# A change to a kernel

A Trainium2 kernel in raw Bass. Each change is traced through the code before it is run; then its result is given, and at the end why.

## The inputs

The reference program's inputs, by name, type and shape:

~~~text
x: float32 [32, 112, 512]
ctx_2048: float32 [32, 375, 512]
mask_Bx1xSxS2_ff0: float32 [32, 1, 112, 375]
L0_xattn_Wq: float32 [512, 512]
L0_xattn_bq: float32 [512]
L0_xattn_Wk: float32 [512, 128]
L0_xattn_bk: float32 [128]
L0_xattn_Wv: float32 [512, 128]
L0_xattn_bv: float32 [128]
L0_xattn_Wo: float32 [512, 512]
L0_xattn_bo: float32 [512]
L0_xattn_gamma: float32 [512]
L0_xattn_beta: float32 [512]
L1_xattn_Wq: float32 [512, 512]
L1_xattn_bq: float32 [512]
L1_xattn_Wk: float32 [512, 128]
L1_xattn_bk: float32 [128]
L1_xattn_Wv: float32 [512, 128]
L1_xattn_bv: float32 [128]
L1_xattn_Wo: float32 [512, 512]
L1_xattn_bo: float32 [512]
L1_xattn_gamma: float32 [512]
L1_xattn_beta: float32 [512]
~~~

## The kernel

This version passes the check below. Parts that the changes do not touch are left out, as marked.

~~~python
import concourse.bass as bass
from concourse import mybir
from contextlib import ExitStack
F32 = mybir.dt.float32
BF16 = mybir.dt.bfloat16
U32 = mybir.dt.uint32
I32 = mybir.dt.int32
ALU = mybir.AluOpType
ACT = mybir.ActivationFunctionType
AX_X = mybir.AxisListType.X
B, S, S2, D = 32, 112, 375, 512
NH, NKV, HD = 32, 8, 16
NG = NH // NKV
LAYERS = 2
PAR = 2
P = 128
DC = D // P
KC = 3
KCS = S2 // KC
GL = NG * S
SCALE = float(HD) ** -0.5
EPS = 1e-6
LOWEST = -3.0e38
UNITS = LAYERS * B // PAR
PER = B // PAR
TERMS = [(0, 0), (0, 1), (1, 0), (1, 1), (0, 2), (2, 0)]
NT = len(TERMS)
KT = NT * HD
PARTS = 3
KM = KT + PARTS
MLOADS = 4
MROW = B * S * S2 // (MLOADS * KCS)
BLOADS = 4
BROW = B * S * S2 // (BLOADS * P)
assert MROW * MLOADS * KCS == B * S * S2 == BROW * BLOADS * P
# ... lines 36 to 46 stand in the diff
    post = i - 1 + p
    proj = i + 1
    stored = i - 1
    return main, ahead, post, proj, stored
def exists(p, i):
    return tuple(0 <= n < UNITS for n in units(p, i))
def layers(p, i):
    return tuple(0 if n < PER else 1 for n in units(p, i))
def starts_layer(p, i):
    return isinstance(i, int) and (p, i) == (0, PER - 1)
def first_values(p, i):
    return isinstance(i, int) and (p, i) == (1, -1)
def first_outputs(p, i):
    return isinstance(i, int) and (p, i) == (1, 0)
def need(eng, sem, value):
    if isinstance(value, int) and value <= 0:
        return
    eng.wait_ge(sem, value)
# ... lines 65 to 67 left out
def cross_attention_two_layers(nc, xT_d, x_d, ctxT_d, mask_d, mflat_d, W, out):
    y_d = nc.dram_tensor("y_mid", (B, S, D), F32, kind="Internal").ap()
    yT_d = nc.dram_tensor("yT_mid", (B, P, DC * S), F32, kind="Internal").ap()
    mbits_d = mflat_d.rearrange("n p m -> (n p m)").rearrange("(n p m) -> n p m", n=BLOADS, p=P)
    with ExitStack() as ctx:
        def sb(name, shape, dt=F32):
            return ctx.enter_context(nc.sbuf_tensor(name, shape, dt))
        def ps(name, shape, dt=F32):
            return ctx.enter_context(nc.psum_tensor(name, shape, dt))
        def sem(name):
            return ctx.enter_context(nc.semaphore(name))
        def two(make, name, *a):
            return [make(f"{name}{n}", *a) for n in range(2)]
        wq = two(sb, "wq", [P, DC, NG, P])
        wk = two(sb, "wk", [P, DC, P])
        wv = two(sb, "wv", [P, DC, P])
        wo = two(sb, "wo", [P, NG, D])
        bq = two(sb, "bq", [P, NG])
        bqs = two(sb, "bqs", [P, NG])
        bk = two(sb, "bk", [P, 1])
        bv = two(sb, "bv", [KCS, P])
        bo = two(sb, "bo", [S, D])
        gamma = two(sb, "gamma", [S, D])
        beta = two(sb, "beta", [S, D])
        ident = sb("ident", [P, P])
        ident4 = sb("ident4", [S, NG, S])
        negident = sb("negident", [S, S], BF16)
        neghalf = sb("neghalf", [S, 1])
        zero = sb("zero", [S, 1])
        pause = sb("pause", [S, 1])
        warm = sb("warm", [1, 1])
        mcols = sb("mcols", [P, BLOADS])
        mcol = sb("mcol", [P, 1])
# ... lines 101 to 110 stand in the diff
        kr = sb("kr", [P, S2])
        kp = two(sb, "kp", [P, PARTS, S2], BF16)
        qs = two(sb, "qs", [P, NKV, GL], BF16)
        ks = two(sb, "ks", [P, NKV, S2], BF16)
        vs = two(sb, "vs", [KCS, KC, NKV, HD, 2])
        scratch = sb("scratch", [S, 2, S2])
# ... lines 117 to 121 left out
        probs = sb("probs", [P, PIECES, 2, GL])
        mbits = probs[:, :, :, :].rearrange("p a b c -> p (a b c)").bitcast(U32)
        oraw = [sb(f"oraw{h}", [P, GL]) for h in range(2)]
        oc = sb("oc", [P, GL])
        osum = sb("osum", [P, GL])
        orec = sb("orec", [P, GL])
        on = sb("on", [P, GL])
        res = sb("res", [S, D])
# ... lines 130 to 132 left out
        veps = sb("veps", [S, 1])
        rstd = sb("rstd", [S, 1])
        zg = sb("zg", [S, D])
        y = two(sb, "y", [S, D])
        yT = sb("yT", [P, DC, S])
        sc = [ps(f"sc{h}", [P, 512]) for h in range(2)]
        ms = [ps(f"ms{h}", [P, 2, 512]) for h in range(2)]
        pv = ps("pv", [P, 512])
        job = ps("job", [P, 512])
# ... lines 142 to 150 left out
        flag_col = sem("flag_col")
        flag_row = sem("flag_row")
        flag_ok = sem("flag_ok")
        ctx_in = two(sem, "ctx_in")
        mask_in = two(sem, "mask_in")
        xT_in = two(sem, "xT_in")
# ... lines 157 to 168 stand in the diff
        k_p3 = two(sem, "k_p3")
        q_p1 = two(sem, "q_p1")
        q_r = two(sem, "q_r")
        q_p2 = two(sem, "q_p2")
        q_p3 = two(sem, "q_p3")
        v_ready = two(sem, "v_ready")
        yT_ready = two(sem, "yT_ready")
        stack = [two(sem, f"stack{p}") for p in range(2)]
# ... lines 177 to 189 left out
        on_ready = two(sem, "on_ready")
        res_ready = two(sem, "res_ready")
        o_evac = two(sem, "o_evac")
        ln = two(sem, "ln")
        rs_ready = two(sem, "rs_ready")
# ... lines 195 to 197 left out
        yT_out = two(sem, "yT_out")
# ... lines 199 to 201 left out
        def _(sp):
            def count(value):
                return value if isinstance(value, int) else sp.snap(value)
            def batch(p, n, layer):
                return count(2 * n + p - B * layer)
            def load_ctx(p, n, layer):
                b, before = batch(p, n, layer), count(n)
                need(sp, v_ps[p], before)
                need(sp, k_ps[p], before)
                sp.dma_start(ctxT[p][:, :, :].rearrange("p a b -> p (a b)"), ctxT_d[b]).then_inc(ctx_in[p], 16)
            def load_mask(p, n, layer):
                b, before = batch(p, n, layer), count(2 * PIECES * n)
# ... lines 214 to 225 stand in the diff
                sp.wait_ge(sc_ps[p], half)
                need(sp, res_ready[p], before)
                need(sp, y_out[p], stored)
                src = x_d if layer == 0 else y_d
                sp.dma_start(xin[p][:, :], src[b]).then_inc(x_in[p], 16)
            def store_y(p, n, layer):
                b, made = batch(p, n, layer), count(n + 1)
                sp.wait_ge(y_ready[p], made)
                dst = y_d if layer == 0 else out
                sp.dma_start(dst[b], y[p][:, :]).then_inc(y_out[p], 16)
            def store_yT(p, n):
                b, made = batch(p, n, 0), count(n + 1)
                sp.wait_ge(yT_ready[p], made)
                sp.dma_start(yT_d[b], yT[:, :, :].rearrange("p a b -> p (a b)")).then_inc(yT_out[p], 16)
            def stack_terms(p, h, dst, src, which, of=range(PARTS)):
                for t, parts in enumerate(TERMS):
                    if parts[which] not in of:
                        continue
                    sp.dma_start(dst[HD * t:HD * t + HD, 4 * h:4 * h + 4, :].rearrange("d g n -> d (g n)"),
                                 src[64 * h:64 * h + 64, parts[which], :]).then_inc(stack[p][h], 16)
            def max_rows(p, h, value):
                sp.wait_ge(mt_evac[p], value)
                sp.dma_start(qs[p][KT:KM, 4 * h:4 * h + 4, :].rearrange("p g n -> p (g n)"), mT[:, :])\
                  .then_inc(m_rows[p][h], 16)
            def outputs(p, h, value):
                sp.wait_ge(pv_evac[p][h], value)
                sp.dma_start(osum[64 * h:64 * h + 64, :], oraw[h][1::2, :]).then_inc(sum_in[p], 16)
                sp.dma_start(oc[64 * h:64 * h + 64, :], oraw[h][0::2, :]).then_inc(o_in[p], 16)
            def slot(p, i, has, lay):
                main, ahead, post, proj, stored = units(p, i)
                m_ok, a_ok, p_ok, j_ok, s_ok = has
                o = 1 - p
                more = not isinstance(ahead, int) or 0 <= ahead + 1 < UNITS
                if j_ok:
                    keys, queries = count(proj + 1), count(2 * proj + 2)
                if m_ok:
                    outs = count(main + 1)
                    if p_ok:
                        weighted = count(2 * post + 2)
                if a_ok:
                    load_mask(o, ahead, lay[1])
                    stack_terms(o, 1, ks[o], kp[o], 1)
                if p_ok:
                    outputs(o, 1, count(post + 1))
                if a_ok:
# ... lines 271 to 302 stand in the diff
                    load_wk(1, w_in[1])
                    load_wq(1, w_in[1])
                    load_wv(1, w_in[1])
                    load_wo(1, w_in[1])
            def load_row(dst, L, key, landed):
                n = dst[L].shape[0]
                sp.dma_start(dst[L][:, :], W[L][key].to_broadcast([n, dst[L].shape[1]])).then_inc(landed, 16)
            def load_wk(L, landed):
                sp.dma_start(wk[L][:, :, :].rearrange("p a b -> p (a b)"), W[L]["Wk"]).then_inc(landed, 16)
                sp.dma_start(bk[L][:, :], W[L]["bk"]).then_inc(landed, 16)
            def load_wq(L, landed):
                sp.dma_start(wq[L][:, :, :, :].rearrange("p a b c -> p (a b c)"), W[L]["Wq"]).then_inc(landed, 16)
                sp.dma_start(bq[L][:, :], W[L]["bq"]).then_inc(landed, 16)
            def load_wv(L, landed):
                sp.dma_start(wv[L][:, :, :].rearrange("p a b -> p (a b)"), W[L]["Wv"]).then_inc(landed, 16)
                load_row(bv, L, "bv", landed)
            def load_wo(L, landed):
                sp.dma_start(wo[L][:, :, :].rearrange("p a b -> p (a b)"), W[L]["Wo"]).then_inc(landed, 16)
                load_row(bo, L, "bo", landed)
                load_row(gamma, L, "gamma", landed)
                load_row(beta, L, "beta", landed)
            load_wk(0, w_k)
# ... lines 325 to 335 stand in the diff
                sp.wait_ge(y_out[p], 16 * UNITS)
        @block.gpsimd
        def _(pool):
            nc.gpsimd.memset(ident[:, :], 0.0).then_inc(ids, 1)
            nc.gpsimd.memset(ident4[:, :, :], 0.0).then_inc(ids, 1)
            nc.gpsimd.memset(negident[:, :], 0.0).then_inc(ids, 1)
            nc.gpsimd.memset(zero[:, :], 0.0).then_inc(ids, 1)
            nc.gpsimd.memset(neghalf[:, :], -0.5).then_inc(ids, 1)
# ... lines 344 to 347 left out
            nc.gpsimd.affine_select(out=ident4[:, :, :], in_=ident4[:, :, :], compare_op=ALU.not_equal, fill=1.0,
                                    base=0, pattern=[[0, NG], [-1, S]], channel_multiplier=1).then_inc(idd, 1)
            nc.gpsimd.affine_select(out=negident[:, :], in_=negident[:, :], compare_op=ALU.not_equal, fill=-1.0,
                                    base=0, pattern=[[-1, S]], channel_multiplier=1).then_inc(idd, 1)
            def slot(p, i, has, lay):
                main, ahead, post, proj, stored = units(p, i)
                m_ok, a_ok, p_ok, j_ok, s_ok = has
# ... lines 355 to 359 left out
                def max_parts(u, h, n, before):
                    cols = mx[u][:, HH * h:HH * h + HH]
                    done = 4 * (2 * n + h)
                    pool.wait_ge(max_done[u], PAIRS * n + PAIRS // 2 * (h + 1))
                    if before is not None:
                        pool.wait_ge(mt_ps[before[0]], before[1])
                    nc.gpsimd.tensor_tensor(mp[:, 0, :], cols, zero[:, :].to_broadcast([S, HH]), ALU.add).then_inc(m_part[u], 1)
                    pool.wait_ge(m_part[u], done + 1)
                    nc.gpsimd.tensor_tensor(mr[:, :], cols, mp[:, 0, :], ALU.subtract).then_inc(m_part[u], 1)
                    pool.wait_ge(m_part[u], done + 2)
                    nc.gpsimd.tensor_tensor(mp[:, 1, :], mr[:, :], zero[:, :].to_broadcast([S, HH]), ALU.add).then_inc(m_part[u], 1)
                    pool.wait_ge(m_part[u], done + 3)
                    nc.gpsimd.tensor_tensor(mp[:, 2, :], mr[:, :], mp[:, 1, :], ALU.subtract)\
                      .then_inc(m_part[u], 1)
                def weighted(h):
                    cols = slice(GL // 2 * h, GL // 2 * (h + 1))
                    if h == 0:
# ... lines 377 to 415 stand in the diff
            def slot(p, i, has, lay):
                main, ahead, post, proj, stored = units(p, i)
                m_ok, a_ok, p_ok, j_ok, s_ok = has
                o = 1 - p
                if starts_layer(p, i):
                    act.wait_ge(w_in[1], 16 * NW[1])
                    act.wait_ge(consts, 3)
                def exp(k):
                    if not m_ok:
                        return
                    if k == 0 and p_ok:
                        act.wait_ge(pv_ps[o], 2 * post + 1)
                    if k == HALF and p_ok:
                        act.wait_ge(pv_ps[o], 2 * post + 2)
                    for j in range(2):
                        act.wait_ge(sc_ps[p], 2 * (PIECES * main + k) + j + 1)
                        nc.scalar.activation(probs[0:KCS, k, j, :], sc[j][0:KCS, 0:GL], ACT.Exp)\
                          .then_inc(exp_done[p], 1)
                def pv_out(u, h, n, before):
                    act.wait_ge(pv_ps[u], 2 * n + h + 1)
                    if before is not None:
                        need(act, sum_in[1 - u], 32 * before)
                        need(act, o_in[1 - u], 32 * before)
                    nc.scalar.copy(oraw[h][:, :], pv[:, 0:GL]).then_inc(pv_evac[u][h], 1)
                def m_out(u, h, n, before):
                    act.wait_ge(mt_ps[u], 2 * n + h + 1)
# ... lines 442 to 491 stand in the diff
                            nc.scalar.copy(qp[:, 1, cols], qr[:, cols]).then_inc(q_p2[p], 1)
            act.wait_ge(warm_set, 1)
            nc.scalar.activation(warm[:, :], warm[:, :], ACT.Exp)
            act.wait_ge(w_k, 16 * NK)
            act.wait_ge(consts, 2)
            run(act, slot)
        @block.vector
        def _(dve):
            nc.vector.memset(warm[:, :], 0.0).then_inc(warm_set, 1)
            for p in range(PAR):
                nc.vector.memset(qs[p][:, :, :].bitcast(U32), 0)
                nc.vector.memset(ks[p][:, :, :], 1.0)
                last = nc.vector.memset(vs[p][:, :, :, :, 1], 1.0)
            last.then_inc(consts, 1)
            dve.wait_ge(w_q, 16 * NQ)
            nc.vector.tensor_scalar(bqs[0][:, :], bq[0][:, :], SCALE, None, ALU.mult).then_inc(consts, 1)
# ... lines 508 to 516 left out
            def slots(masked):
                def slot(p, i, has, lay):
                    main, ahead, post, proj, stored = units(p, i)
                    m_ok, a_ok, p_ok, j_ok, s_ok = has
# ... lines 521 to 528 left out
                    def maximum(j):
                        dve.wait_ge(ms_ps[o], PAIRS * ahead + j + 1)
                        if masked:
                            nc.vector.tensor_tensor(scratch[:, :, :], ms[j % 2][0:S, :, 0:S2],
                                                    mask[o][:, :].unsqueeze(1).to_broadcast([S, 2, S2]), ALU.add)\
                              .then_inc(m_masked[o], 1)
                            dve.wait_ge(m_masked[o], PAIRS * ahead + j + 1)
                            nc.vector.tensor_reduce(mx[o][:, 2 * j:2 * j + 2], scratch[:, :, :], AX_X, ALU.max)\
                              .then_inc(max_done[o], 1)
                            dve.wait_ge(max_done[o], PAIRS * ahead + j + 1)
                        else:
                            nc.vector.tensor_reduce(mx[o][:, 2 * j:2 * j + 2], ms[j % 2][0:S, :, 0:S2], AX_X, ALU.max)\
                              .then_inc(max_done[o], 1)
# ... lines 542 to 549 left out
                    def reciprocal(n):
                        if n == 0:
                            dve.wait_ge(sum_in[o], 32 * (post + 1))
                        nc.vector.reciprocal(orec[:, S * n:S * n + S], osum[:, S * n:S * n + S])\
                          .then_inc(o_rec[o], 1)
                    def residual():
                        dve.wait_ge(o_ps[p], stored + 1)
                        dve.wait_ge(res_ready[p], stored + 1)
                        nc.vector.tensor_tensor(tsum[:, :], job[0:S, 0:D], res[:, :], ALU.add)\
                          .then_inc(o_evac[p], 1)
                    def statistics():
                        dve.wait_ge(o_evac[p], stored + 1)
                        nc.vector.bn_stats(stats[:, :], tsum[:, :]).then_inc(ln[p], 1)
                    def deviation():
                        dve.wait_ge(ln[p], 3 * stored + 1)
                        nc.vector.memset(pause[:, :], 0.0)
                        nc.vector.bn_aggr(mv[:, :], stats[:, :]).then_inc(ln[p], 1)
                        dve.wait_ge(ln[p], 3 * stored + 2)
                        nc.vector.tensor_scalar(veps[:, :], mv[:, 1:2], EPS, None, ALU.add).then_inc(ln[p], 1)
                    def centred():
                        nc.vector.scalar_tensor_tensor(out=zg[:, :], in0=tsum[:, :], scalar=mv[:, 0:1], in1=gamma[lay[4]][:, :],
                                                       op0=ALU.subtract, op1=ALU.mult).then_inc(zg_ready[p], 1)
                    def result_rows():
                        dve.wait_ge(rs_ready[p], stored + 1)
                        dve.wait_ge(zg_ready[p], stored + 1)
                        need(dve, y_out[p], 16 * stored)
                        if not isinstance(stored, int) or 0 < stored <= PER:
                            need(dve, t_ps[p], stored if lay[4] == 0 else PER)
                        nc.vector.scalar_tensor_tensor(out=y[p][:, :], in0=zg[:, :], scalar=rstd[:, 0:1], in1=beta[lay[4]][:, :],
                                                       op0=ALU.mult, op1=ALU.add).then_inc(y_ready[p], 1)
                    for k in range(PIECES):
                        if k == 0 and a_ok and masked:
# ... lines 582 to 607 stand in the diff
            with dve.If(any_mask == 0):
                run(dve, slots(False))
            with dve.Else():
                run(dve, slots(True))
        @block.tensor
        def _(pe):
            def slots(masked):
                def slot(p, i, has, lay):
                    main, ahead, post, proj, stored = units(p, i)
                    m_ok, a_ok, p_ok, j_ok, s_ok = has
# ... lines 618 to 624 left out
                    job_free = [(o_evac[p], stored + 1) if s_ok else (mt_evac[p], 2 * main + 1) if m_ok else None]
                    def take_job_bank():
                        if job_free[0] is not None:
                            pe.wait_ge(*job_free[0])
                    def scores(k):
                        chunk, groups = piece(k)
                        if k == 0 or k == HALF:
                            pe.wait_ge(m_rows[p][k // HALF], 16 * (main + 1))
                        rows = slice(KCS * chunk, KCS * chunk + KCS)
                        for j, g in enumerate(groups):
# ... lines 635 to 638 left out
                            last = nc.tensor.matmul(sc[j][0:KCS, 0:GL], ks[p][0:KM, g, rows], qs[p][0:KM, g, :],
                                                    start=True, stop=not masked)
                            if masked:
                                last = nc.tensor.matmul(sc[j][0:KCS, 0:GL], mask[p][:, rows],
# ... lines 643 to 645 left out
                    def maximum(j):
                        if j % (PAIRS // 2) == 0:
                            pe.wait_ge(stack[o][2 * j // PAIRS], 16 * NSTACK * (ahead + 1))
                        if j >= 2:
                            pe.wait_ge(max_done[o], PAIRS * ahead + j - 1)
                        elif m_ok:
                            pe.wait_ge(max_done[p], PAIRS * main + PAIRS - 1 + j)
                        for n in range(2):
                            g, c = (2 * j + n) // NG, (2 * j + n) % NG
                            last = nc.tensor.matmul(ms[j % 2][0:S, n, 0:S2], qs[o][0:KT, g, S * c:S * c + S], ks[o][0:KT, g, :],
                                                    start=True, stop=True)
                        last.then_inc(ms_ps[o], 1)
                    def values(u, h, n):
# ... lines 659 to 668 left out
                        for chunk in range(KC):
                            pe.wait_ge(exp_done[u], 2 * (PIECES * n + HALF * h + 2 * chunk + 2))
                            for j in range(4):
                                last = nc.tensor.matmul(pv[32 * j:32 * j + 32, 0:GL],
# ... lines 673 to 675 left out
                        last.then_inc(pv_ps[u], 1)
# ... lines 677 to 682 left out
                    def project_values(chunks):
                        if 0 in chunks:
                            take_job_bank()
                        for c in chunks:
                            for t in range(DC):
                                last = nc.tensor.matmul(job[0:KCS, P * c:P * c + P], ctxT[o][:, t, KCS * c:KCS * c + KCS],
                                                        wv[lay[1]][:, t, :], start=(t == 0), stop=(t == DC - 1))
                        if KC - 1 in chunks:
                            last.then_inc(v_ps[o], 1)
                            job_free[0] = (v_ready[o], ahead + 1)
                    def project_keys(chunks):
                        if 0 in chunks:
                            if p_ok:
                                pe.wait_ge(pv_evac[o][1], post + 1)
                            pe.wait_ge(ctx_in[p], 16 * (proj + 1))
                        for t in chunks:
                            last = nc.tensor.matmul(pv[:, 0:S2], wk[lay[3]][:, t, :], ctxT[p][:, t, :],
# ... lines 700 to 717 stand in the diff
                        elif p_ok:
                            pe.wait_ge(pv_evac[o][1], post + 1)
                        pe.wait_ge(y_ready[p], stored + 1)
                        for t in range(DC):
# ... lines 722 to 769 stand in the diff
            pe.wait_ge(w_k, 16 * NK)
            pe.wait_ge(w_q, 16 * NQ)
            slots(False)(*FIRST, exists(*FIRST), layers(*FIRST))
            pe.wait_ge(idd, 3)
            pe.wait_ge(flag_col, BLOADS + 1)
# ... lines 775 to 777 left out
            with pe.If(any_mask == 0):
                run(pe, slots(False), after=FIRST)
            with pe.Else():
                run(pe, slots(True), after=FIRST)
FIRST = (0, -1)
def run(eng, slot, after=None):
    def at(i):
# ... lines 785 to 837 left out
~~~

## The check

Each version is built for the chip and then run in the instruction-level simulator with its race detector on. The run must end, and the outputs must be finite and agree with the reference within bounds. A version can fail by a data race, a semaphore race, a deadlock, NaN or inf, wrong values, a read of memory that it has not written, or a refusal by the build. The simulator fills memory that was never written with NaN and refuses most reads of bytes that still belong to an earlier tile. The race detector takes semaphore waits and drains, with what follows from them, as order. Queue order serves between TensorE's matmuls and transposes, except in the row-tile case below; on another engine it does not order a compute instruction's write after an earlier compute instruction's read, whatever the distance. It also counts as data races, when nothing orders them, two engines on one PSUM bank and 32-partition quadrant, reads included; two matmuls from different row tiles of one tiling mode into one bank and quadrant; and two Pool instructions in which different Q7 cores both read or both write the same 16 partitions, the cores being counted from each operand's start partition. A wait on an engine's compute instruction covers its earlier compute instructions. Most reads of SBUF or PSUM bytes last written under another tensor's name are refused, padding included.

## Change 1, to the kernel above

~~~diff
--- before.py
+++ after.py
@@ -36,11 +36,25 @@
 PIECES = 12
 HALF = PIECES // 2
 PAIRS = NH // 2
-PAIRS_AT = [2, 2, 1, 2, 0, 1, 1, 1, 2, 2, 1, 1]
-PAIR0 = [sum(PAIRS_AT[:k]) for k in range(PIECES + 1)]
+PAIRS_AT = [[1, 1, 1, 1, 1, 1, 1, 2, 1, 2, 2, 2],[1, 1, 1, 1, 2, 1, 1, 1, 2, 2, 2, 1]]
+PAIR0 = [[sum(at[:k]) for k in range(PIECES + 1)] for at in PAIRS_AT]
 HH = NH // 2
 NSTACK = 2 * NT
-assert KCS * KC == S2 and PAIR0[-1] == PAIRS and KM <= P and PAIR0[7] >= PAIRS // 2
+LATE_HEADS_AT = [{}, {0: (2,), 1: (3,)}]
+HEADS_AT = [{10: (0,), 11: (1,)}, {8: (0,), 9: (1,), 10: (2,), 11: (3,)}]
+KEYS_AT = [{2: (0,), 3: (1, 2), 4: (3,)}, {2: (0, 1), 3: (2, 3)}]
+VALUES_AT = [{1: (0, 1), 2: (2,)}, {4: (0, 1), 5: (2,)}]
+QUERIES_AT = [{4: (0,), 5: (1,), 6: (2,), 7: (3,)}, {}]
+COLUMNS_AT = [(9, 3), (7, 2)]
+TURNED_AT = [6, 6]
+FIRST_HALF_AT = [8, 7]
+QUERY_PARTS_AT = [7, 4]
+RESIDUAL_AT = [0, 1]
+ROWS_AT = [4, 3]
+RECIPROCALS_AT = [4, 4]
+KEYS_END = [max(at) for at in KEYS_AT]
+VALUES_END = [max(at) for at in VALUES_AT]
+assert KCS * KC == S2 and KM <= P and all(at[-1] == PAIRS and at[n[0]] >= PAIRS // 2 for at, n in zip(PAIR0, COLUMNS_AT))
 def units(p, i):
     main = i
     ahead = i + p
@@ -101,10 +115,10 @@
         mrow = sb("mrow", [1, 2])
         mflag = sb("mflag", [1, 1], I32)
         ctxT = two(sb, "ctxT", [P, DC, S2])
-        xT = two(sb, "xT", [P, DC, S])
+        xT = sb("xT", [P, DC, PAR, S])
         xin = two(sb, "xin", [S, D])
         mask = two(sb, "mask", [S, S2])
-        qf = sb("qf", [P, GL])
+        qf = sb("qf", [P, PAR, GL])
         qr = sb("qr", [P, GL])
         qp = sb("qp", [P, PARTS, GL], BF16)
         kf = sb("kf", [P, S2])
@@ -157,12 +171,12 @@
         x_in = two(sem, "x_in")
         k_ps = two(sem, "k_ps")
         v_ps = two(sem, "v_ps")
-        q_ps = two(sem, "q_ps")
+        q_ps = sem("q_ps")
         o_ps = two(sem, "o_ps")
         t_ps = two(sem, "t_ps")
         mt_ps = two(sem, "mt_ps")
         k_evac = two(sem, "k_evac")
-        q_evac = two(sem, "q_evac")
+        q_evac = sem("q_evac")
         k_p1 = two(sem, "k_p1")
         k_r = two(sem, "k_r")
         k_p2 = two(sem, "k_p2")
@@ -214,12 +228,12 @@
                 need(sp, sc_ps[p], before)
                 sp.dma_start(mask[p][:, :], mask_d[b]).then_inc(mask_in[p], 16)
             def load_xT(p, n, layer):
-                b, before = batch(p, n, layer), count(n)
+                b, before = batch(p, n, layer), count(NG * n)
                 turned = count(16 * (n - PER) + 16) if layer == 1 else 0
-                need(sp, q_ps[p], before)
+                need(sp, q_ps, before)
                 need(sp, yT_out[p], turned)
                 src = xT_d if layer == 0 else yT_d
-                sp.dma_start(xT[p][:, :, :].rearrange("p a b -> p (a b)"), src[b]).then_inc(xT_in[p], 16)
+                sp.dma_start(xT[:, :, p, :], src[b].rearrange("p (a b) -> p a b", a=DC)).then_inc(xT_in[p], 16)
             def load_x(p, n, layer):
                 b, before, half = batch(p, n, layer), count(n), count(2 * (PIECES * n + HALF))
                 stored = count(16 * (n - PER) + 16) if layer == 1 else 0
@@ -271,32 +285,44 @@
                     stack_terms(o, 1, qs[o], qp, 0)
                 if m_ok:
                     max_rows(p, 1, count(2 * main + 2))
+                turned = stored if p == 1 else stored - 1
+                if not isinstance(turned, int) and lay[4] == 0 or isinstance(turned, int) and 0 <= turned < PER:
+                    store_yT(o, turned)
                 if s_ok:
                     store_y(p, stored, lay[4])
-                if more and not (isinstance(ahead, int) and ahead + 1 == 0):
-                    after = lay[3] if not isinstance(ahead, int) else 0 if ahead + 1 < PER else 1
-                    load_ctx(o, ahead + 1, after)
-                    load_xT(o, ahead + 1, after)
+                if p == 1 and (not isinstance(proj, int) or 0 < proj + 1 < UNITS):
+                    after = lay[3] if not isinstance(proj, int) else 0 if proj + 1 < PER else 1
+                    for u in range(PAR):
+                        load_xT(u, proj + 1, after)
+                if more and p == 0 and not (isinstance(ahead, int) and ahead + 1 == 0):
+                    load_ctx(o, ahead + 1, lay[3] if not isinstance(ahead, int) else 0 if ahead + 1 < PER else 1)
                 if m_ok:
                     load_x(p, main, lay[0])
                 if j_ok:
                     sp.wait_ge(k_p3[p], keys)
                     stack_terms(p, 0, ks[p], kp[p], 1)
+                if more and p == 1 and not (isinstance(ahead, int) and ahead + 1 == 0):
+                    load_ctx(o, ahead + 1, lay[3] if not isinstance(ahead, int) else 0 if ahead + 1 < PER else 1)
+                if j_ok:
                     sp.wait_ge(q_p1[p], queries)
                     stack_terms(p, 0, qs[p], qp, 0, of=(0,))
+                    if p == 1:
+                        sp.wait_ge(q_p2[p], queries)
+                        stack_terms(p, 0, qs[p], qp, 0, of=(1,))
+                if a_ok and p == 1:
+                    max_rows(o, 0, count(2 * ahead + 1))
                 if m_ok:
                     if p_ok:
                         sp.wait_ge(on_ready[o], weighted)
                     outputs(p, 0, outs)
-                if a_ok:
+                if a_ok and p == 0:
                     max_rows(o, 0, count(2 * ahead + 1))
                 if j_ok:
-                    sp.wait_ge(q_p2[p], queries)
-                    stack_terms(p, 0, qs[p], qp, 0, of=(1,))
+                    if p == 0:
+                        sp.wait_ge(q_p2[p], queries)
+                        stack_terms(p, 0, qs[p], qp, 0, of=(1,))
                     sp.wait_ge(q_p3[p], queries)
                     stack_terms(p, 0, qs[p], qp, 0, of=(2,))
-                if s_ok and lay[4] == 0:
-                    store_yT(p, stored)
                 if isinstance(i, int) and (p, i) == FIRST:
                     load_wo(0, w_in[0])
                 if isinstance(i, int) and (p, i) == (1, 1):
@@ -325,11 +351,11 @@
             load_ctx(0, 0, 0)
             load_wq(0, w_q)
             load_xT(0, 0, 0)
+            load_xT(1, 0, 0)
             for n in range(BLOADS):
                 sp.dma_start(mbits[:, BROW * n:BROW * (n + 1)], mbits_d[n]).then_inc(mf_in[n], 16)
             load_wv(0, w_v)
             load_ctx(1, 0, 0)
-            load_xT(1, 0, 0)
             sp.wait_ge(consts, 1)
             run(sp, slot)
             for p in range(PAR):
@@ -377,39 +403,67 @@
                         pool.wait_ge(o_in[o], 32 * (post + 1))
                     pool.wait_ge(o_rec[o], 4 * post + 2 * h + 2)
                     nc.gpsimd.tensor_tensor(on[:, cols], oc[:, cols], orec[:, cols], ALU.mult).then_inc(on_ready[o], 1)
-                if m_ok:
-                    max_parts(p, 1, main, (p, 2 * main + 1))
-                if s_ok:
-                    pool.wait_ge(ln[p], 3 * (stored + 1))
-                    nc.gpsimd.tensor_tensor(rstd[:, :], veps[:, :], neghalf[:, :], ALU.pow).then_inc(rs_ready[p], 1)
-                if p_ok:
-                    pool.wait_ge(x_in[o], 16 * (post + 1))
-                    if s_ok:
-                        pool.wait_ge(o_evac[p], stored + 1)
-                    nc.gpsimd.tensor_tensor(res[:, :], xin[o][:, :], bo[lay[2]][:, :], ALU.add).then_inc(res_ready[o], 1)
-                if j_ok:
+                def key_parts():
                     pool.wait_ge(k_p1[p], proj + 1)
                     nc.gpsimd.tensor_tensor(kr[:, :], kf[:, :], kp[p][:, 0, :], ALU.subtract).then_inc(k_r[p], 1)
                     pool.wait_ge(k_p2[p], proj + 1)
                     nc.gpsimd.tensor_tensor(kp[p][:, 2, :], kr[:, :], kp[p][:, 1, :], ALU.subtract).then_inc(k_p3[p], 1)
-                if p_ok:
-                    weighted(0)
-                if a_ok:
-                    max_parts(o, 0, ahead, (p, 2 * main + 2) if m_ok else None)
-                if j_ok:
+                def query_rests():
                     for h in range(2):
                         cols = slice(GL // 2 * h, GL // 2 * (h + 1))
                         pool.wait_ge(q_p1[p], 2 * proj + h + 1)
-                        nc.gpsimd.tensor_tensor(qr[:, cols], qf[:, cols], qp[:, 0, cols], ALU.subtract)\
+                        nc.gpsimd.tensor_tensor(qr[:, cols], qf[:, p, cols], qp[:, 0, cols], ALU.subtract)\
                           .then_inc(q_r[p], 1)
-                if p_ok:
-                    weighted(1)
-                if j_ok:
+                def query_parts():
                     for h in range(2):
                         cols = slice(GL // 2 * h, GL // 2 * (h + 1))
                         pool.wait_ge(q_p2[p], 2 * proj + h + 1)
                         nc.gpsimd.tensor_tensor(qp[:, 2, cols], qr[:, cols], qp[:, 1, cols], ALU.subtract)\
                           .then_inc(q_p3[p], 1)
+                def deviations():
+                    pool.wait_ge(ln[p], 3 * (stored + 1))
+                    nc.gpsimd.tensor_tensor(rstd[:, :], veps[:, :], neghalf[:, :], ALU.pow).then_inc(rs_ready[p], 1)
+                def residual_rows():
+                    pool.wait_ge(x_in[o], 16 * (post + 1))
+                    if s_ok:
+                        pool.wait_ge(o_evac[p], stored + 1)
+                    nc.gpsimd.tensor_tensor(res[:, :], xin[o][:, :], bo[lay[2]][:, :], ALU.add).then_inc(res_ready[o], 1)
+                if m_ok:
+                    max_parts(p, 1, main, (p, 2 * main + 1))
+                if p == 0:
+                    if s_ok:
+                        deviations()
+                    if p_ok:
+                        residual_rows()
+                    if j_ok:
+                        key_parts()
+                    if p_ok:
+                        weighted(0)
+                    if a_ok:
+                        max_parts(o, 0, ahead, (p, 2 * main + 2) if m_ok else None)
+                    if j_ok:
+                        query_rests()
+                    if p_ok:
+                        weighted(1)
+                    if j_ok:
+                        query_parts()
+                else:
+                    if s_ok:
+                        deviations()
+                    if j_ok:
+                        key_parts()
+                    if p_ok:
+                        residual_rows()
+                    if j_ok:
+                        query_rests()
+                    if p_ok:
+                        weighted(0)
+                    if a_ok:
+                        max_parts(o, 0, ahead, (p, 2 * main + 2) if m_ok else None)
+                    if j_ok:
+                        query_parts()
+                    if p_ok:
+                        weighted(1)
             run(pool, slot)
         @block.scalar
         def _(act):
@@ -442,50 +496,61 @@
                     if before is not None:
                         need(act, m_rows[before[0]][1 - h], 16 * before[1])
                     nc.scalar.copy(mT[:, :], job[0:PARTS * HH, 0:S]).then_inc(mt_evac[u], 1)
+                def k_out():
+                    act.wait_ge(k_ps[p], proj + 1)
+                    if a_ok:
+                        act.wait_ge(k_r[o], ahead + 1)
+                    if m_ok:
+                        act.wait_ge(stack[p][0], 16 * NSTACK * (main + 1))
+                        act.wait_ge(stack[p][1], 16 * NSTACK * (main + 1))
+                    nc.scalar.activation(kf[:, :], pv[:, 0:S2], ACT.Identity, bias=bk[lay[3]][:, 0:1])\
+                      .then_inc(k_evac[p], 1)
+                    act.wait_ge(k_evac[p], proj + 1)
+                    nc.scalar.copy(kp[p][:, 0, :], kf[:, :]).then_inc(k_p1[p], 1)
+                def q_out(heads):
+                    act.wait_ge(q_ps, NG * proj + heads[-1] + 1)
+                    if heads[0] == 0:
+                        for u in range(PAR):
+                            need(act, q_r[u], 2 * proj)
+                    for c in heads:
+                        nc.scalar.activation(qf[:, :, S * c:S * c + S],
+                                             job[:, PAR * S * (c % 2):PAR * S * (c % 2 + 1)].rearrange("p (u l) -> p u l", u=PAR),
+                                             ACT.Identity, bias=bqs[lay[3]][:, c:c + 1], scale=SCALE).then_inc(q_evac, 1)
+                def rows_out():
+                    act.wait_ge(t_ps[p], stored + 1)
+                    if not isinstance(stored, int) or 2 * stored + p > 0:
+                        need(act, yT_out[o], 16 * (stored + p))
+                    nc.scalar.copy(yT[:, :, :].rearrange("p a b -> p (a b)"), pv[:, 0:GL])\
+                      .then_inc(yT_ready[p], 1)
                 for k in range(PIECES):
                     exp(k)
                     if k == 0 and p_ok:
                         pv_out(o, 1, post, post + o)
-                    if k == 4 and j_ok:
-                        act.wait_ge(k_ps[p], proj + 1)
-                        if a_ok:
-                            act.wait_ge(k_r[o], ahead + 1)
-                        if m_ok:
-                            act.wait_ge(stack[p][0], 16 * NSTACK * (main + 1))
-                            act.wait_ge(stack[p][1], 16 * NSTACK * (main + 1))
-                        nc.scalar.activation(kf[:, :], pv[:, 0:S2], ACT.Identity, bias=bk[lay[3]][:, 0:1])\
-                          .then_inc(k_evac[p], 1)
-                        act.wait_ge(k_evac[p], proj + 1)
-                        nc.scalar.copy(kp[p][:, 0, :], kf[:, :]).then_inc(k_p1[p], 1)
-                    if k == 3 and m_ok:
-                        m_out(p, 1, main, (p, main + 1))
-                    if k == 5 and j_ok:
+                    if k == KEYS_END[p] + 1 and j_ok:
                         act.wait_ge(k_r[p], proj + 1)
                         nc.scalar.copy(kp[p][:, 1, :], kr[:, :]).then_inc(k_p2[p], 1)
-                    if k == 6 and s_ok and lay[4] == 0:
-                        act.wait_ge(t_ps[p], stored + 1)
-                        if not isinstance(stored, int) or 2 * stored + p > 0:
-                            need(act, yT_out[o], 16 * (stored + p))
-                        nc.scalar.copy(yT[:, :, :].rearrange("p a b -> p (a b)"), pv[:, 0:GL])\
-                          .then_inc(yT_ready[p], 1)
-                    if k == 6 and j_ok:
-                        act.wait_ge(q_ps[p], proj + 1)
+                    if k == COLUMNS_AT[p][1] and m_ok:
+                        m_out(p, 1, main, (p, main + 1))
+                    if k == KEYS_END[p] and j_ok:
+                        k_out()
+                    if k == TURNED_AT[p] and s_ok and lay[4] == 0:
+                        rows_out()
+                    if k in QUERIES_AT[p] and j_ok:
+                        q_out(QUERIES_AT[p][k])
+                    if k == QUERY_PARTS_AT[p] and j_ok:
                         if a_ok:
                             act.wait_ge(q_r[o], 2 * (ahead + 1))
                             act.wait_ge(stack[o][0], 16 * NSTACK * (ahead + 1))
                             act.wait_ge(stack[o][1], 16 * NSTACK * (ahead + 1))
-                        for c in range(NG):
-                            nc.scalar.activation(qf[:, S * c:S * c + S], job[:, S * c:S * c + S], ACT.Identity,
-                                                 bias=bqs[lay[3]][:, c:c + 1], scale=SCALE).then_inc(q_evac[p], 1)
                         for h in range(2):
                             cols = slice(GL // 2 * h, GL // 2 * (h + 1))
-                            act.wait_ge(q_evac[p], NG * proj + 2 * h + 2)
-                            nc.scalar.copy(qp[:, 0, cols], qf[:, cols]).then_inc(q_p1[p], 1)
-                    if k == 7 and m_ok:
+                            act.wait_ge(q_evac, NG * proj + 2 * h + 2)
+                            nc.scalar.copy(qp[:, 0, cols], qf[:, p, cols]).then_inc(q_p1[p], 1)
+                    if k == FIRST_HALF_AT[p] and m_ok:
                         pv_out(p, 0, main, main + p if p_ok else None)
-                    if k == 7 and a_ok:
+                    if k == COLUMNS_AT[p][0] and a_ok:
                         m_out(o, 0, ahead, (p, main + 1) if m_ok else None)
-                    if k == 8 and j_ok:
+                    if k == QUERY_PARTS_AT[p] + 2 and j_ok:
                         for h in range(2):
                             cols = slice(GL // 2 * h, GL // 2 * (h + 1))
                             act.wait_ge(q_r[p], 2 * proj + h + 1)
@@ -582,26 +647,20 @@
                             dve.wait_ge(mask_in[o], 16 * (ahead + 1))
                         if k == 7 and a_ok and not masked:
                             dve.wait_ge(mask_in[o], 16 * (ahead + 1))
-                        for step in range(max(PAIRS_AT[k], 1)):
-                            if a_ok and step < PAIRS_AT[k]:
-                                maximum(PAIR0[k] + step)
-                            if k == 0 and step == 0 and s_ok:
+                        for step in range(max(PAIRS_AT[p][k], 1)):
+                            if a_ok and step < PAIRS_AT[p][k]:
+                                maximum(PAIR0[p][k] + step)
+                            if k == RESIDUAL_AT[p] and step == 0 and s_ok:
                                 residual()
                                 statistics()
                                 deviation()
-                            if k == 2 and step == 0 and a_ok:
+                            if k == VALUES_END[p] and step == 0 and a_ok:
                                 values()
-                            if k == 4 and s_ok:
+                            if k == ROWS_AT[p] and step == 0 and s_ok:
                                 centred()
                                 result_rows()
-                            if k == 4 and p_ok:
-                                reciprocal(0)
-                            if k == 5 and p_ok:
-                                reciprocal(1)
-                            if k == 6 and p_ok:
-                                reciprocal(2)
-                            if k == 7 and p_ok:
-                                reciprocal(3)
+                            if step == 0 and 0 <= k - RECIPROCALS_AT[p] < NG and p_ok:
+                                reciprocal(k - RECIPROCALS_AT[p])
                 return slot
             dve.wait_ge(flag_ok, 2)
             any_mask = dve.value_load(mflag[0:1, 0:1], min_val=0, max_val=1)
@@ -700,18 +759,18 @@
                                                     start=(t == 0), stop=(t == DC - 1))
                         if DC - 1 in chunks:
                             last.then_inc(k_ps[p], 1)
-                    def project_outputs(heads):
+                    def project_outputs(u, n, layer, heads):
                         if 0 in heads:
                             take_job_bank()
-                            pe.wait_ge(on_ready[o], 2 * post + 1)
+                            pe.wait_ge(on_ready[u], 2 * n + 1)
                         if 2 in heads:
-                            pe.wait_ge(on_ready[o], 2 * post + 2)
+                            pe.wait_ge(on_ready[u], 2 * n + 2)
                         for c in heads:
-                            last = nc.tensor.matmul(job[0:S, 0:D], on[:, S * c:S * c + S], wo[lay[2]][:, c, :],
+                            last = nc.tensor.matmul(job[0:S, 0:D], on[:, S * c:S * c + S], wo[layer][:, c, :],
                                                     start=(c == 0), stop=(c == NG - 1))
                         if NG - 1 in heads:
-                            last.then_inc(o_ps[o], 1)
-                            job_free[0] = (o_evac[o], post + 1)
+                            last.then_inc(o_ps[u], 1)
+                            job_free[0] = (o_evac[u], n + 1)
                     def transpose_rows():
                         if j_ok:
                             pe.wait_ge(k_evac[p], proj + 1)
@@ -722,48 +781,47 @@
                             last = nc.tensor.transpose(pv[:, S * t:S * t + S], y[p][:, P * t:P * t + P], ident[0:S, 0:S])
                         last.then_inc(t_ps[p], 1)
                     def project_queries(heads):
+                        if heads[0] % 2 == 0:
+                            take_job_bank()
                         if 0 in heads:
-                            take_job_bank()
-                            pe.wait_ge(xT_in[p], 16 * (proj + 1))
+                            for u in range(PAR):
+                                pe.wait_ge(xT_in[u], 16 * (proj + 1))
                         for c in heads:
                             for t in range(DC):
-                                last = nc.tensor.matmul(job[:, S * c:S * c + S], wq[lay[3]][:, t, c, :], xT[p][:, t, :],
+                                last = nc.tensor.matmul(job[:, PAR * S * (c % 2):PAR * S * (c % 2 + 1)], wq[lay[3]][:, t, c, :],
+                                                        xT[:, t, :, :].rearrange("p u l -> p (u l)"),
                                                         start=(t == 0), stop=(t == DC - 1))
-                        if NG - 1 in heads:
-                            last.then_inc(q_ps[p], 1)
-                            job_free[0] = (q_evac[p], NG * (proj + 1))
+                        last.then_inc(q_ps, len(heads))
+                        job_free[0] = (q_evac, NG * proj + heads[-1] + 1)
                     for k in range(PIECES):
-                        pairs = iter(range(PAIR0[k], PAIR0[k + 1]) if a_ok else ())
+                        pairs = iter(range(PAIR0[p][k], PAIR0[p][k + 1]) if a_ok else ())
                         def next_maximum():
                             for j in [j for _, j in zip(range(1), pairs)]:
                                 maximum(j)
                         if m_ok:
                             scores(k)
-                        next_maximum()
+                        if k > 0 or p == 0:
+                            next_maximum()
+                        if k in LATE_HEADS_AT[p] and s_ok:
+                            project_outputs(p, stored, lay[4], LATE_HEADS_AT[p][k])
                         if k == 0 and p_ok:
                             values(o, 1, post)
-                        if k == 1 and a_ok:
-                            project_values((0, 1))
-                        if k == 2 and a_ok:
-                            project_values((2,))
-                        if k == 3 and j_ok:
-                            project_keys((0,))
-                        if k == 3 and m_ok:
+                        if k in KEYS_AT[p] and j_ok:
+                            project_keys(KEYS_AT[p][k])
+                        if k == COLUMNS_AT[p][1] and m_ok:
                             max_columns(p, 1, main)
-                        if k == 4 and j_ok:
-                            project_keys((1, 2, 3))
-                        if k == 5 and j_ok:
-                            project_queries((0, 1))
-                        if k == 6 and s_ok and lay[4] == 0:
+                        if k in VALUES_AT[p] and a_ok:
+                            project_values(VALUES_AT[p][k])
+                        if k == TURNED_AT[p] and s_ok and lay[4] == 0:
                             transpose_rows()
-                        if k == 6 and j_ok:
-                            project_queries((2, 3))
-                        if k == 7 and m_ok:
+                        if k in QUERIES_AT[p] and j_ok:
+                            project_queries(QUERIES_AT[p][k])
+                        if k == FIRST_HALF_AT[p] and m_ok:
                             values(p, 0, main)
-                        if k == 7 and a_ok:
+                        if k == COLUMNS_AT[p][0] and a_ok:
                             max_columns(o, 0, ahead)
-                        if k >= 8 and p_ok:
-                            project_outputs((k - 8,))
+                        if k in HEADS_AT[p] and p_ok:
+                            project_outputs(o, post, lay[2], HEADS_AT[p][k])
                         next_maximum()
                 return slot
             pe.wait_ge(idd, 3)
~~~

### Trace

1. Hunks in order.
- Constants: `PAIRS_AT`, `PAIR0` and the placement tables become per-parity.
- Buffers: `xT` becomes one [P, DC, PAR, S] tile and `qf` becomes [P, PAR, GL] (1792 bytes more per partition). `q_ps` and `q_evac` become single semaphores.
- SP: `load_xT` is regated on `q_ps >= NG * n`. `store_yT` moves to the next slot. The `load_xT` calls for both parities move to p == 1. `load_ctx` and `max_rows` are reordered, and the preamble loads xT[1] earlier.
- Pool: bodies become functions, with a different order for p == 1. `qr` reads `qf[:, p, cols]`.
- ACT: new `k_out`, `q_out` and `rows_out`. `q_out` drains the `job` bank one head at a time.
- DVE: placements move to the tables.
- PE: `project_outputs` gains late heads. `project_queries` does both parities per head, one head per piece, into `job` columns 0:224 or 224:448.

2. Pair tables. Row 0 is seven ones, then 2, 1, 2, 2, 2, a sum of 16. Row 1 is 1,1,1,1,2,1,1,1,2,2,2,1, also 16. PAIR0[0][9] = 10 and PAIR0[1][7] = 8, both at least 8, so the assert holds. On PE, p = 1 skips the first `next_maximum()` at k = 0, but the trailing call issues pair 0. No piece has more than 2 pairs, so none is dropped.

3. Is the `xT` reload safe? Slot (1, i) loads n = proj + 1 = i + 2 for both u, after `q_ps >= 4(i+2)`. Slot (0, i) issues the four heads of proj = i + 1, each with `last.then_inc(q_ps, len(heads))`, so the count reaches 4(i+2) once xT has been read. For n = 0 both loads are in the preamble, and PE waits `xT_in[u]` for both. This closes.

4. Does `qf` have a write after an unordered read on ACT? `q_out((0,))` waits `need(act, q_r[u], 2 * proj)` for both u. Pool increments `q_r` after waiting `q_p1`, which the ACT copy of `qf` increments. Both earlier readers are therefore covered. In slot 1 the copy waits `q_evac >= NG * proj + 2 * h + 2` with the same proj = i + 1 that slot 0 filled, so the numbering agrees.

5. Late heads. Slot (0, i) puts heads 0 and 1 of unit (1, i-1) into `job` at k = 10 and 11. Slot (1, i) adds heads 2 and 3 at k = 0 and 1, with stored = i - 1 and the same u = 1. No other `job` use falls between: `max_columns` in slot 1 starts at k = 2 and the values at k = 4. Could `weighted(1)` of slot 1 overwrite `on` under the late heads? Pool first runs `deviations()`, which waits `ln[p] >= 3 * (stored + 1)`. That follows `o_evac`, which follows `o_ps` from head 3, so it closes. `res` is likewise guarded by `pool.wait_ge(o_evac[p], stored + 1)`.

6. `store_yT`. Slot (1, i) stores (0, i-1), and slot (0, i) stores (1, i-2). ACT's `rows_out` in slot (0, i) wants `yT_out[1] >= 16(i-1)`. SP issues that store after `max_rows(p, 1)`, fed by k = 3, ahead of the k = 6 drain. Unit (1, 15) is stored in slot (0, 17) only if i = 17 is an int there. `run` is left out, so that stays undecided.

7. The `job` bank under the split queries. The PE code is:
`if heads[0] % 2 == 0: take_job_bank()`
and then the matmuls go to `job[:, PAR * S * (c % 2):PAR * S * (c % 2 + 1)]`. The table is `{4: (0,), 5: (1,), 6: (2,), 7: (3,)}`. Head 0 writes columns 0:224, and head 1 writes columns 224:448. Each row of `job` is 512 fp32, exactly one 2 KiB bank, so both halves lie in one bank and cover all four quadrants.

8. Trip FIRST = (0, -1), with proj = 0. At k = 4 PE writes head 0 and q_ps becomes 1. ACT at k = 4 runs `act.wait_ge(q_ps, NG * proj + heads[-1] + 1)`, a wait for 1, and then reads `job[:, 0:224]`. At k = 5 PE has heads = (1,) and 1 % 2 is 1, so `take_job_bank()` is skipped. m_ok, a_ok, p_ok and s_ok are all false, so there are no scores, maxima, values or transposes. No wait stands between head 0 and head 1. PE writes `job[:, 224:448]` while ACT may be reading columns 0:224. Head 1 does not follow ACT's read, and the read does not follow head 1, because it waits only for 1.

9. Do disjoint columns excuse it? The Trainium skill's PSUM page says that a TensorE write and a ScalarE read of one bank and 32-partition quadrant collide even at disjoint columns, and that guarding must be by bank and quadrant. The check counts the same thing as a data race. The old code had all four heads behind one `q_ps` increment before ACT's first read, so no overlap existed.

10. Does a steady slot close it through the exp chain? ACT issues `exp(4)` before `q_out((0,))` in the k = 4 body. A score wait at k = 5 on the previous piece's exp would cover only `exp(4)`; the lines that hold it are left out. The printed `maximum` waits are on `max_done` from DVE, which does not follow `q_evac`. In any case FIRST has no scores. Head 2 does wait: `job_free[0]` is then `(q_evac, 2)`. Head 3 at k = 7 repeats the gap against ACT's read of head 2.

11. Remaining places. For slot (1, -1), `job_free` starts as None. The values come at k = 4, after maxima that wait `stack[0][0]`, which follows q_p1 and all four `q_evac`, so this closes. The SP order in p = 1 puts `max_rows(o, 0)` before the `on_ready` wait. Pool reaches `max_parts(o, 0)` after `weighted(0)`, which needs reciprocals at DVE k = 4 and 5 and the `q_p1` copies at ACT k = 4. None of these needs that row DMA, so no cycle shows. The new activation operands are [P, 2, 112] on both sides, with SBUF output and PSUM input, which is legal for ScalarE.

12. Weighing. The unguarded write of query head 1 beside ACT's drain of head 0 is present in the very first slot on every schedule, with no semaphore path either way. It outranks the undecided `store_yT` boundary, which would only matter much later. The forecast is a data race on the `job` PSUM bank between TensorE and ScalarE.

Verdict before the run: it fails with a data race (chance of passing: 4 in 100).

### Result

The version failed with a data race.

~~~text
PsumBankConflict: PSUM bank conflict (core 0): Activation READ(job) and the earlier PE WRITE(job) both use PSUM bank 7, partitions 0-31, and nothing orders them: the earlier instruction is PE instruction #12 and engine Activation is only synchronized with PE instructions through #8.
Prior Instruction I-8088 :  PE Matmult out=[dt.float32@job_set+224:[[512, 128], [1, 224]]] in=[dt.float32@xT_set+672:[[896, 128], [1, 224]], dt.float32@wq0_set+1664:[[2048, 128], [1, 128]]] start_tensor_calc=False stop_tensor_calc=True tile_size=(128, 128) tile_position=(0, 0)  update:S[q_ps]++1
Current Instruction I-2319 : ACT Activation wait:S[q_ps]>=1 out=[dt.float32@qf_set:[[896, 128], [448, 2], [1, 112]]] in=[dt.float32@job_set:[[512, 128], [1, 224]], dt.float32@bqs0_set:[[4, 128], [1, 1]], 0.25, 0] func=ActivationFunctionType.Identity  update:S[q_evac]++1
~~~

## Trying a fix

Steps 7 and 8 found this fault: PE instruction #12 is head 1's last matmul into `job+224`, while the Activation read of `job` waits only `q_ps>=1` and is synchronized through PE #8. Heads 1 and 3 both skip `take_job_bank()`; each needs the preceding head's `q_evac` count.

~~~diff
--- before.py
+++ after.py
@@ -782,6 +782,5 @@
                         last.then_inc(t_ps[p], 1)
                     def project_queries(heads):
-                        if heads[0] % 2 == 0:
-                            take_job_bank()
+                        take_job_bank()
                         if 0 in heads:
                             for u in range(PAR):
~~~

`job_free` already holds `(q_evac, NG * proj + heads[-1] + 1)` after each head, so heads 1, 2 and 3 now follow the drain of their predecessor and head 0 keeps its old wait. ACT drains each head from work that PE has issued by the same piece, so no cycle appears. The remaining risk is a fault hidden by the early stop, above all the moved `store_yT` at the layer boundary, which rests on the left-out `run`. Chance of passing: 77 in 100.

The patched version passed the check.

The run confirms that one wait per head orders the printed accesses; the patched version was not run on a chip. The patch cures the fault, for heads 1 and 3 alike, and keeps the split queries. It gives up the overlap of the matmuls of heads 1 and 3 with the drain of the head before. The forecast's no-cycle reason is incomplete: ACT's drain of head 1 also comes behind `act.wait_ge(k_r[p], proj + 1)`, which Pool signals. The moved `store_yT` was not tested alone.

## Why change 1 failed

The deciding rule, from the PSUM page and the check, goes by bank and 32-partition quadrant. Before the change, `q_ps` was incremented once, after the last head, so ACT's first read followed every query matmul.

A chip would be harmed when the accesses overlap in time. The PSUM page measured a TensorE write against a ScalarE read in one bank and quadrant as `PSUM_COLLISION` with wrong read data, disjoint columns included. The failing kernel on a chip: not run.

The trace in hindsight. Step 8 decided it, with step 9 supplying the rule. The key matmuls and two heads of four matmuls each account for the message's instruction numbers. Step 10 touched left-out score lines but rested on FIRST, where no scores exist. Step 6 left the `store_yT` boundary at slot (0, 17) open because `run` is left out. The patched version keeps those lines and passes the check, so the simulator run shows no failure there. Its pass also agrees with the closures of the late heads in step 5 and of the SP order in step 11, though it tests neither alone.

To carry over. When a matmul group that was signalled once is split into parts signalled one by one, check that the next part is ordered after the other engine's read of the previous part, or that read after the next part, whenever both lie in one PSUM bank and quadrant, even at disjoint columns.
